# A change to a kernel

A Trainium2 kernel in Tile for eight cores. Each change is traced through the code before it is run; then its result is given, and at the end why.

## The inputs

From the reference program:

~~~python
kernel_name = 'mk_seq_postln_d2_jaxref_r8_36e66a'
~~~

The reference program's inputs, by name, type and shape, before any split over the cores:

~~~text
L0_attn_x: bfloat16 [4, 512, 512]
L0_attn_Wqkv: bfloat16 [512, 384]
L0_attn_bqkv: bfloat16 [384]
L0_attn_Wo: bfloat16 [128, 512]
L0_attn_bo: bfloat16 [512]
L0_ffn_gate_w: bfloat16 [2048, 512]
L0_ffn_gate_scale: bfloat16 [2048, 1]
L0_ffn_up_w: bfloat16 [2048, 512]
L0_ffn_up_scale: bfloat16 [2048, 1]
L0_ffn_down_w: bfloat16 [512, 2048]
L0_ffn_down_scale: bfloat16 [512, 1]
L1_attn_Wqkv: bfloat16 [512, 384]
L1_attn_bqkv: bfloat16 [384]
L1_attn_Wo: bfloat16 [128, 512]
L1_attn_bo: bfloat16 [512]
L1_ffn_w1: bfloat16 [1376, 512]
L1_ffn_w2: bfloat16 [1376, 512]
L1_ffn_w3: bfloat16 [512, 1376]
~~~

## The kernel

This version passes the check below.

~~~python
import math
import concourse.bass as bass
from concourse import mybir
from concourse.libnrt import PhysicalAddress, get_dma_mask_from_physical, logical_to_physical_core_id
from concourse.masks import make_identity
A = mybir.AluOpType
AF = mybir.ActivationFunctionType
AX = mybir.AxisListType
BF = mybir.dt.bfloat16
F32 = mybir.dt.float32
I16 = mybir.dt.int16
I32 = mybir.dt.int32
EIGHT = ("core_a", "core_b", "hbm")
NF4 = [-1.0, -0.6961928009986877, -0.5250730514526367, -0.39491748809814453, -0.28444138169288635,
       -0.18477343022823334, -0.09105003625154495, 0.0, 0.07958029955625534, 0.16093020141124725,
       0.24611230194568634, 0.33791524171829224, 0.44070982933044434, 0.5626170039176941,
       0.7229568362236023, 1.0]
BOUNDS = [(a + b) * 0.5 for a, b in zip(NF4[:-1], NF4[1:])]
NSCALE = 32766.0
def _bf(v):
    import numpy as np
    u = np.array([v], np.float32).view(np.uint32).astype(np.uint64)
    u = ((u + 0x7FFF + ((u >> 16) & 1)) >> 16) << 16
    return float(u.astype(np.uint32).view(np.float32)[0])
def _chain(codes):
    steps, acc = [], 0.0
    for c in codes:
        d = _bf(_bf(c) - acc)
        steps.append(d)
        acc = _bf(acc + d)
    return steps
def input_shard_spec():
    return {
        "L0_attn_x": (("core_a", "core_b"), None, None),
        "L0_ffn_gate_w": (EIGHT, None),
        "L0_ffn_gate_scale": (EIGHT, None),
        "L0_ffn_up_w": (EIGHT, None),
        "L0_ffn_up_scale": (EIGHT, None),
        "L0_ffn_down_w": (None, EIGHT),
        "L1_ffn_w1": (None, EIGHT),
        "L1_ffn_w2": (None, EIGHT),
        "L1_ffn_w3": (EIGHT, None),
    }
def kernel(tc, ins, outs):
    nc = tc.nc
    E = mybir.EngineType
    with tc.sbuf_pool(name="cst", bufs=1) as cp, tc.sbuf_pool(name="wk", bufs=2) as wk, tc.sbuf_pool(name="hp", bufs=1) as hp, \
            tc.psum_pool(name="ps", bufs=2) as ps, \
            tc.manual_schedule(engines={E.PE, E.Activation, E.DVE, E.Pool, E.SP}):
        _body(tc, nc, ins, outs, cp, wk, hp, ps)
def _body(tc, nc, ins, outs, cp, wk, hp, ps):
    V, S, P, T = nc.vector, nc.scalar, nc.gpsimd, nc.tensor
    out = outs[0][:, :, :].rearrange("b s d -> (b s) d")
    G = [list(range(8))]
    SC = 1.0 / math.sqrt(128.0)
    def ct(shape, dt, name):
        return cp.tile(shape, dt, name=name)
    def bank(tag, dt=F32):
        return ps.tile([128, 512] if dt == F32 else [128, 1024], dt, name=tag, tag=tag)
    xa = ct([128, 4, 512], BF, "xa")
    x_d = ins["L0_attn_x"][0, :, :].rearrange("(h p j) c -> p h (j c)", h=2, p=128, j=2)
    xv = xa[:].rearrange("p (h j) c -> p h (j c)", h=2)
    gud = ct([128, 3, 1024], BF, "gud")
    gw = gud[:, 0, :].rearrange("p (a b) -> p a b", a=2)
    uw = gud[:, 1, :].rearrange("p (a b) -> p a b", a=2)
    dw = gud[:, 2, :].rearrange("p (a b) -> p a b", a=4)
    wqkv = [ct([128, 4, 384], BF, f"wqkv{l}") for l in range(2)]
    wo = [ct([128, 512], BF, f"wo{l}") for l in range(2)]
    bqkv = [ct([128, 3], BF, f"bqkv{l}") for l in range(2)]
    bob = [ct([128, 512], BF, f"bob{l}") for l in range(2)]
    gsc = ct([128, 3, 4], BF, "gsc")
    nf = ct([128, 33, 64], BF, "nf")
    part = ct([128, 4], F32, "part")
    pall = [ct([128, 8, 2], F32, f"pall{h}") for h in range(2)]
    wz = ct([128, 128], BF, "wz")
    V.memset(wz[:], 0.0)
    def warm(n, tag="o"):
        pt = bank(tag)
        for _ in range(n):
            T.matmul(pt[:], lhsT=wz[:], rhs=wz[:].unsqueeze(1).to_broadcast([128, 4, 128]), start=True, stop=True)
    zero = ct([128, 1], F32, "zero")
    junk = ct([128, 1], BF, "junk")
    guT = [ct([128, 2, 4, 128], BF, f"guT{j}") for j in range(2)]
    guA = [ct([128, 8, 2, 4, 128], BF, f"guA{j}") for j in range(2)]
    dT = ct([128, 2, 512], BF, "dT")
    dA = ct([128, 8, 2, 512], BF, "dA")
    w12A = ct([128, 8, 1376], BF, "w12A")
    w3A = ct([128, 8, 11, 64], BF, "w3A")
    kv = ct([128, 512], BF, "kv")
    kvr = ct([128, 512], BF, "kvr")
    yo = [ct([128, 512], BF, f"yo{i}") for i in range(2)]
    g0 = guA[0][:].rearrange("p r m c h -> p (r m c h)")
    yA = [g0[:, 4096 * i:4096 * (i + 1)].rearrange("p (r d) -> p r d", r=8) for i in range(2)]
    shared = [*pall, guA[0], guA[1], dA, w12A, w3A, kvr]
    with tc.collective(replica_groups=G, shared_outs=[t[:] for t in shared], sems=13) as cc:
        P.memset(nf[:, 10:11, :], 0.0)
        P.memset(nf[:, 21:22, :], 0.0)
        P.memset(nf[:, 32:33, :], 0.0)
        P.memset(gsc[:, 0:2, 2:4], 0.0)
        w3T = ct([128, 11, 64], BF, "w3T")
        P.memset(w3T[96:128, 10, :], 0.0)
        mhalf = ct([128, 1], F32, "mhalf")
        P.memset(mhalf[:], -0.5)
        ident = ct([128, 128], BF, "ident")
        make_identity(nc, ident[:])
        ones = ct([128, 128], F32, "ones")
        P.memset(ones[:], 1.0)
        V.memset(zero[:], 0.0)
        V.memset(part[:, 3:4], 0.0)
        bqf = [ct([128, 3], F32, f"bqf{l}") for l in range(2)]
        sp = ct([128, 3, 4], F32, "sp")
        sn = ct([128, 3, 4], F32, "sn")
        def load_wqkv(l):
            nc.sync.dma_start(out=wqkv[l][:], in_=ins[f"L{l}_attn_Wqkv"][:, :].rearrange("(k p) f -> p k f", p=128))
        def load_wo(l):
            nc.sync.dma_start(out=wo[l][:], in_=ins[f"L{l}_attn_Wo"][:, :])
            nc.sync.dma_start(out=bob[l][:], in_=ins[f"L{l}_attn_bo"][:].unsqueeze(0).to_broadcast([128, 512]))
        def load_b(l, eng):
            with nc.allow_non_contiguous_dma(reason="small bias"):
                eng.dma_start(out=bqkv[l][:], in_=ins[f"L{l}_attn_bqkv"][:].rearrange("(k p) -> p k", p=128))
        nc.sync.dma_start(out=gw[:], in_=ins["L0_ffn_gate_w"][:, :].rearrange("(j p) d -> p j d", p=128))
        nc.sync.dma_start(out=uw[:], in_=ins["L0_ffn_up_w"][:, :].rearrange("(j p) d -> p j d", p=128))
        sp_pid = nc.sync.partition_id()
        half = sp_pid % 2
        nc.sync.dma_start(out=xv[:, 0:1, :], in_=x_d[:, bass.ds(half, 1), :])
        nc.sync.dma_start(out=xv[:, 1:2, :], in_=x_d[:, bass.ds(1 - half, 1), :])
        load_wqkv(0)
        nc.sync.dma_start(out=dw[:], in_=ins["L0_ffn_down_w"][:, :].rearrange("(b p) h -> p b h", p=128))
        with nc.allow_non_contiguous_dma(reason="small scales"):
            S.dma_start(out=gsc[:, 0, 0:2], in_=ins["L0_ffn_gate_scale"][:, :].rearrange("(j p) o -> p (j o)", p=128))
            S.dma_start(out=gsc[:, 1, 0:2], in_=ins["L0_ffn_up_scale"][:, :].rearrange("(j p) o -> p (j o)", p=128))
            S.dma_start(out=gsc[:, 2, 0:4], in_=ins["L0_ffn_down_scale"][:, :].rearrange("(j p) o -> p (j o)", p=128))
        load_b(0, S)
        load_wo(0)
        for w, key in ((0, "L1_ffn_w1"), (1, "L1_ffn_w2")):
            src = ins[key][:, :]
            nc.sync.dma_start(out=nf[:, 11 * w:11 * w + 10, :], in_=src[0:1280, :].rearrange("(p t) d -> p t d", t=10))
            nc.sync.dma_start(out=nf[0:96, 11 * w + 10, :], in_=src[1280:1376, :])
        w3f = ins["L1_ffn_w3"][:, :].rearrange("(pr two) h -> pr (two h)", two=2)
        for g in range(4):
            n = min(704, 2752 - 704 * g)
            nc.sync.dma_start(out=nf[32 * g:32 * g + 32, 22:33, :].rearrange("p a b -> p (a b)")[:, 0:n],
                              in_=w3f[:, 704 * g:704 * g + n])
        load_b(1, nc.sync)
        load_wqkv(1)
        load_wo(1)
        def evac_bias(dst, src, bias, eng):
            if eng == "s":
                S.activation(out=dst, in_=src, func=AF.Identity, bias=bias)
            else:
                V.tensor_scalar(out=dst, in0=src, scalar1=bias, scalar2=None, op0=A.add)
        def copy(dst, src, eng):
            if eng == "s":
                S.activation(out=dst, in_=src, func=AF.Copy)
            else:
                V.tensor_copy(dst, src)
        sems = list(cc.sems)
        def bcast(dst, src, rep, sizes=None):
            s = sems.pop(0)
            inc = cc.remote_dma_broadcast_einops(dst, src, remote_sem=s, repeat=rep, sizes=sizes)
            cc.wait_inc(s, inc, acquire=[dst])
        def peer(arm, rank):
            phys = logical_to_physical_core_id(arm.logical - arm.logical % 8 + rank, arm.node_id_4)
            return PhysicalAddress.from_phys(phys, node_id=arm.node_id_4), get_dma_mask_from_physical(arm.pa.phys, phys)
        def pair_swap(dst, src):
            s = sems.pop(0)
            for arm in tc.SwitchCoreId([mybir.EngineType.Pool]):
                pa, mask = peer(arm, arm.logical % 8 ^ 1)
                cc.remote_dma(dst, src, remote_sem=s, pid=pa.pnc, routing_id=pa.rid, dma_engine_mask=mask)
                cc.wait_inc(s, mask.bit_count(), acquire=[dst])
        def gather(dst, src):
            halves = [(range(1, 4), sems.pop(0)), (range(4, 8), sems.pop(0))]
            for arm in tc.SwitchCoreId([mybir.EngineType.Pool]):
                me = arm.logical % 8
                for ranks, s in halves:
                    if me in ranks:
                        pa, mask = peer(arm, 0)
                        cc.remote_dma(dst[:, me, :], src, remote_sem=s, pid=pa.pnc, routing_id=pa.rid, dma_engine_mask=mask)
                    if not me:
                        n = sum(peer(arm, r)[1].bit_count() for r in ranks)
                        cc.wait_inc(s, n, acquire=[dst[:, ranks[0]:ranks[-1] + 1, :]])
        am = ct([128, 33], F32, "am")
        rv = ct([128, 33], F32, "rv")
        actq = []
        def fillA(n):
            for _ in range(n):
                if actq:
                    actq.pop(0)()
        def absmax(c):
            s = slice(11 * c, 11 * c + 11)
            V.tensor_reduce(out=am[:, s], in_=nf[:, s, :], axis=AX.X, op=A.max, apply_absolute_value=True)
            V.tensor_scalar(out=rv[:, s], in0=am[:, s], scalar1=1e-30, scalar2=1.0 / NSCALE, op0=A.max, op1=A.mult)
            V.reciprocal(rv[:, s], rv[:, s])
        nis, done = {}, [0, 0, 0]
        def scale_in(c):
            nis[c] = wk.tile([128, 704], I16, name="ni")
            def one(t):
                S.activation(out=nis[c][:, t * 64:(t + 1) * 64], in_=nf[:, 11 * c + t, :], func=AF.Copy, scale=rv[:, 11 * c + t:11 * c + t + 1])
                done[c] += 1
            actq.extend([lambda t=t: one(t) for t in range(11)])
        NEG = list(zip(range(6, -1, -1), _chain(NF4[6::-1])))
        POS = list(zip(range(7, 15), _chain(NF4[8:])))
        halfsum = {}
        def nf4():
            nacc = pacc = None
            while done[0] < 11:
                fillA(1)
            for k in range(8):
                if k == 4:
                    absmax(2)
                    yield 1000
                if k < 7:
                    i, d = NEG[k]
                    t = wk.tile([128, 704], BF, name="nt", bufs=5)
                    V.tensor_scalar(out=t[:], in0=nis[0][:], scalar1=BOUNDS[i] * NSCALE, scalar2=d, op0=A.is_le, op1=A.mult)
                    if nacc is None:
                        nacc = t
                    else:
                        a2 = wk.tile([128, 704], BF, name="na")
                        P.tensor_tensor(out=a2[:], in0=nacc[:], in1=t[:], op=A.add)
                        nacc = a2
                    yield 255
                i, d = POS[k]
                t = wk.tile([128, 704], BF, name="pa") if pacc is None else wk.tile([128, 704], BF, name="pt", bufs=1)
                V.tensor_scalar(out=t[:], in0=nis[0][:], scalar1=BOUNDS[i] * NSCALE, scalar2=d, op0=A.is_gt, op1=A.mult)
                if pacc is None:
                    pacc = t
                    yield 255
                else:
                    a2 = wk.tile([128, 704], BF, name="pa")
                    V.tensor_tensor(out=a2[:], in0=pacc[:], in1=t[:], op=A.add)
                    pacc = a2
                    yield 750
            halfsum["sum"] = sm = wk.tile([128, 704], BF, name="nsum", bufs=1)
            P.tensor_tensor(out=sm[:], in0=pacc[:], in1=nacc[:], op=A.add)
        def nf4_join():
            sm = halfsum["sum"]
            def one(t):
                S.activation(out=wq[0][:, t, :], in_=sm[:, t * 64:(t + 1) * 64], func=AF.Copy, scale=am[:, t:t + 1])
            actq.extend([lambda t=t: one(t) for t in range(11)])
        masks = {1: [], 2: []}
        steps = [(i, d, A.is_le) for i, d in zip(range(6, -1, -1), _chain(NF4[6::-1]))]
        steps += [(i, d, A.is_gt) for i, d in zip(range(7, 15), _chain(NF4[8:]))]
        total = {1: 6, 2: 6}
        accs = {}
        slots = []
        def dead():
            xTf, xaf, wqf = (a[:].rearrange("p a b -> p (a b)") for a in (xT, xa, wqkv[0]))
            gf = gud[:].rearrange("p a b -> p (a b)")
            slots.extend(gf[:, 704 * k:704 * (k + 1)] for k in range(4))
            slots.extend(a[:, 704 * k:704 * (k + 1)] for a in (xTf, xaf, wqf) for k in range(2))
        def mask_steps(c, pairs, quads):
            while done[c] < 11:
                fillA(1)
            first, pairsum = None, []
            for n, (i, d, op) in enumerate(steps):
                while not slots:
                    yield 1 << 30
                t = slots.pop(0)
                V.tensor_scalar(out=t, in0=nis[c][:], scalar1=BOUNDS[i] * NSCALE, scalar2=d, op0=op, op1=A.mult)
                yield 255
                if n >= 2 * pairs:
                    masks[c].append(t)
                elif first is None:
                    first = t
                else:
                    V.tensor_tensor(out=first, in0=first, in1=t, op=A.add)
                    pairsum.append(first)
                    if len(pairsum) == 2 and quads:
                        a, b = pairsum
                        P.tensor_tensor(out=a, in0=a, in1=b, op=A.add)
                        slots.append(b)
                        masks[c].append(a)
                        pairsum.clear()
                        quads -= 1
                    elif not quads:
                        masks[c].append(pairsum.pop())
                    slots.append(t)
                    first = None
                    yield 435
        def accumulate(c, n):
            for _ in range(n):
                if c not in accs:
                    accs[c] = [bank("u"), bank("g"), 0] if c == 1 else [bank("o"), bank("tp"), 0]
                acc = accs[c]
                k = acc[2]
                acc[2] += 1
                while not masks[c]:
                    fill(1)
                t = masks[c].pop(0)
                T.matmul(acc[0][:], lhsT=ident[:], rhs=t[:, 0:512], start=k == 0, stop=k == total[c] - 1)
                T.matmul(acc[1][:, 0:192], lhsT=ident[:], rhs=t[:, 512:704], start=k == 0, stop=k == total[c] - 1)
                slots.append(t)
        def scaled(c, h):
            a, b = ((0, 8), (8, 11))[h]
            V.tensor_tensor(out=wq[c][:, a:b, :], in0=blocks(accs[c][h][:, 0:(b - a) * 64]),
                            in1=am[:, 11 * c + a:11 * c + b].unsqueeze(2).to_broadcast([128, b - a, 64]), op=A.mult)
        wq = [ct([128, 11, 64], BF, f"wq{c}") for c in range(3)]
        w3q = wq[2]
        wT = {}
        def finish12(c, t0, n, tag):
            if t0 == 0:
                wT[c] = wk.tile([64, 1376], BF, name="wT")
            pt = bank(tag, BF)
            cols = 0
            for t in range(t0, t0 + n):
                r = 128 if t < 10 else 96
                T.transpose(pt[0:64, cols:cols + r], wq[c][0:r, t, :], ident[0:r, 0:r])
                cols += r
            S.activation(out=wT[c][:, t0 * 128:t0 * 128 + cols], in_=pt[0:64, 0:cols], func=AF.Copy)
        def trans12(c, tag="tp"):
            finish12(c, 0, 8, tag)
            finish12(c, 8, 3, tag)
        def send12(c):
            bcast(w12A[:, 4 * c:4 * c + 4, :], wT[c][:], "R (i q) f -> S (R q) i f", {"i": 4, "q": 16})
        def scatter3():
            wT[2] = w3o = wk.tile([64, 1376], BF, name="wT")
            w3qf = w3q[:].rearrange("p a b -> p (a b)")
            for g, f0, n, odd, h0 in ((0, 0, 704, 0, 0), (1, 0, 672, 0, 704), (1, 672, 32, 1, 0), (2, 0, 704, 1, 32), (3, 0, 640, 1, 736)):
                nc.sync.dma_start(out=w3o[odd:64:2, h0:h0 + n], in_=w3qf[32 * g:32 * g + 32, f0:f0 + n])
        def finish3():
            pt = bank("tp", BF)
            w3o = wT[2]
            w3p = w3o[:, 0:1280].rearrange("o (p t) -> o t p", t=10)
            for t in range(11):
                if t < 10:
                    T.transpose(pt[:, t * 64:(t + 1) * 64], w3p[:, t, :], ident[0:64, 0:64])
                else:
                    T.transpose(pt[0:96, t * 64:(t + 1) * 64], w3o[:, 1280:1376], ident[0:64, 0:64])
            S.activation(out=w3T[:, 0:10, :].rearrange("p a b -> p (a b)"), in_=pt[:, 0:640], func=AF.Copy)
            S.activation(out=w3T[0:96, 10, :], in_=pt[0:96, 640:704], func=AF.Copy)
            bcast(w3A[:].rearrange("p r t o -> p r (t o)"), w3T[:].rearrange("p t o -> p (t o)"), "R p f -> S p R f")
        def nf4_all():
            yield from nf4()
            dead()
            yield from mask_steps(1, 7, 2)
            yield from mask_steps(2, 7, 2)
        gen = nf4_all()
        def fill(budget):
            while budget > 0:
                c = next(gen, None)
                if c is None:
                    return
                budget -= c
        def blocks(t):
            return t.rearrange("p (a b) -> p a b", b=64)
        def flat(t):
            return t.rearrange("p a b -> p (a b)")
        scr = hp.tile([128, 1024], BF, name="da")
        S.activation(out=scr[:], in_=flat(gw[:]), func=AF.Abs, accum_out=part[:, 0:1])
        V.tensor_reduce(out=part[:, 1:2], in_=flat(uw[:]), axis=AX.X, op=A.add, apply_absolute_value=True)
        bcast(pall[0][:], part[:, 0:2], "R p k -> S p R k")
        V.tensor_copy(sp[:], gsc[:])
        V.tensor_scalar(out=sn[:], in0=gsc[:], scalar1=-1.0, scalar2=None, op0=A.mult)
        V.tensor_copy(bqf[0][:], bqkv[0][:])
        xT = ct([128, 4, 512], BF, "xT")
        warm(10)
        pts = [bank("tp", BF) for _ in range(2)]
        for h in range(2):
            for c in range(4):
                for k in range(2 * h, 2 * h + 2):
                    T.transpose(pts[c // 2][:, (c % 2) * 512 + k * 128: (c % 2) * 512 + (k + 1) * 128], xa[:, k, c * 128:(c + 1) * 128], ident[:])
            if h == 0:
                warm(3)
        for c in range(4):
            copy(xT[:, c, :], pts[c // 2][:, (c % 2) * 512:(c % 2 + 1) * 512], "vs"[c % 2])
        KT = ct([128, 512], BF, "KT0")
        QT = [ct([128, 256], BF, f"QT{l}") for l in range(2)]
        V0 = ct([128, 4, 128], BF, "V0")
        qp, kp = bank("u"), bank("g")
        for c in range(4):
            T.matmul(kp[:], lhsT=wqkv[0][:, c, 128:256], rhs=xT[:, c, :], start=c == 0, stop=c == 3)
            T.matmul(qp[:, 0:256], lhsT=wqkv[0][:, c, 0:128], rhs=xT[:, c, 0:256], start=c == 0, stop=c == 3)
        red = ct([128, 4], F32, "red")
        thr = ct([128, 2, 3], F32, "thr")
        k7 = 0.7 / (2048.0 * 512.0)
        def threshold_sum(h, n):
            V.tensor_reduce(out=red[:, 2 * h:2 * h + 2], in_=pall[h][:].rearrange("p r k -> p k r"), axis=AX.X, op=A.add)
            tp = bank("o")
            T.matmul(tp[:, 0:n], lhsT=ones[:], rhs=red[:, 2 * h:2 * h + n], start=True, stop=True)
            return tp
        def threshold_scale(tp, h, n):
            V.tensor_scalar(out=thr[:, 0, 2 * h:2 * h + n], in0=tp[:, 0:n], scalar1=k7, scalar2=None, op0=A.mult)
            V.tensor_scalar(out=thr[:, 1, 2 * h:2 * h + n], in0=tp[:, 0:n], scalar1=-k7, scalar2=None, op0=A.mult)
        threshold_scale(threshold_sum(0, 2), 0, 2)
        def ternary(dst_p, dst_n, src, m, col):
            V.tensor_scalar(out=dst_p, in0=src, scalar1=thr[:, 0, m:m + 1], scalar2=sp[:, m, col:col + 1], op0=A.is_gt, op1=A.mult)
            V.tensor_scalar(out=dst_n, in0=src, scalar1=thr[:, 1, m:m + 1], scalar2=sn[:, m, col:col + 1], op0=A.is_lt, op1=A.mult)
        tern = {}
        def gu_tern(j, m):
            a = wk.tile([128, 512], BF, name="ta")
            b = wk.tile([128, 512], BF, name="tb")
            ternary(a[:], b[:], (gw, uw)[m][:, j, :], m, j)
            tern[j, m] = a, b
        def gu_trans(j, m):
            a, b = tern[j, m]
            pt = bank("tp")
            for c in range(4):
                T.matmul(pt[:, c * 128:(c + 1) * 128], lhsT=a[:, c * 128:(c + 1) * 128], rhs=ident[:], start=True, stop=False)
                T.matmul(pt[:, c * 128:(c + 1) * 128], lhsT=b[:, c * 128:(c + 1) * 128], rhs=ident[:], start=False, stop=True)
            S.activation(out=guT[j][:, m, :, :].rearrange("p a b -> p (a b)"), in_=pt[:], func=AF.Copy)
        def gu_send(j):
            bcast(guA[j][:].rearrange("p r m c h -> p r (m c h)"), guT[j][:].rearrange("p m c h -> p (m c h)"),
                  "R p f -> S p R f")
        da = hp.tile([128, 4, 256], BF, name="da")
        db = hp.tile([128, 4, 256], BF, name="db")
        def d_tern(b4):
            ternary(da[:, b4, :], db[:, b4, :], dw[:, b4, :], 2, b4)
        def d_trans():
            for j in range(2):
                pt = bank("tp")
                for b4 in range(4):
                    T.matmul(pt[:, b4 * 128:(b4 + 1) * 128], lhsT=da[:, b4, j * 128:(j + 1) * 128], rhs=ident[:], start=True, stop=False)
                    T.matmul(pt[:, b4 * 128:(b4 + 1) * 128], lhsT=db[:, b4, j * 128:(j + 1) * 128], rhs=ident[:], start=False, stop=True)
                S.activation(out=dT[:, j, :], in_=pt[:], func=AF.Copy)
            bcast(dA[:].rearrange("p r j o -> p r (j o)"), dT[:].rearrange("p j o -> p (j o)"), "R p f -> S p R f")
        def bias_row(l, tag):
            bp = bank(tag)
            T.matmul(bp[:], lhsT=bqkv[l][:, 2:3].to_broadcast([128, 128]), rhs=wo[l][:], start=True, stop=False)
            T.matmul(bp[:], lhsT=ident[:], rhs=bob[l][:], start=False, stop=True)
            b = ct([128, 512], F32, f"bo{l}")
            S.activation(out=b[:], in_=bp[:], func=AF.Copy)
            return b
        def score_mm(l, i, keys):
            sc = bank("o")
            n = 512 // len(keys)
            for h, kh in enumerate(keys):
                T.matmul(sc[:, h * n:(h + 1) * n], lhsT=QT[l][:, i * 128:(i + 1) * 128], rhs=kh, start=True, stop=True)
            return sc
        def softmax(sc, i):
            nm = wk.tile([128, 1], F32, name=f"nm{i}")
            mx = wk.tile([128, 1], F32, name=f"mx{i}")
            V.tensor_reduce(out=mx[:], in_=sc[:], axis=AX.X, op=A.max)
            V.tensor_scalar(out=nm[:], in0=mx[:], scalar1=-SC, scalar2=None, op0=A.mult)
            pr = hp.tile([128, 512], BF, name=f"pr{i}")
            sm = wk.tile([128, 1], F32, name=f"sm{i}")
            S.activation(out=pr[:], in_=sc[:], func=AF.Exp, bias=nm[:], scale=SC, accum_out=sm[:])
            return pr, sm
        def probsT(pr, i, eng):
            pt = bank("tp", BF)
            for k in range(4):
                T.transpose(pt[:, k * 128:(k + 1) * 128], pr[:, k * 128:(k + 1) * 128], ident[:])
            pT = hp.tile([128, 4, 128], BF, name=f"pT{i}")
            copy(pT[:].rearrange("p a b -> p (a b)"), pt[:, 0:512], eng)
            return pT
        def pv(i, pT, vals, eng):
            op = bank("u")
            for k in range(4):
                T.matmul(op[:, 0:128], lhsT=vals(k), rhs=pT[:, k, :], start=k == 0, stop=k == 3)
            oT = wk.tile([128, 128], BF, name=f"oT{i}")
            copy(oT[:], op[:, 0:128], eng)
            return oT
        def proj_o(l, oT):
            wp = bank("g")
            T.matmul(wp[:], lhsT=oT[:], rhs=wo[l][:], start=True, stop=True)
            return wp
        def pv_wo(l, i, pT, vals, eng):
            return proj_o(l, pv(i, pT, vals, eng))
        def residual(wp, sm, xb, i):
            ri = wk.tile([128, 1], F32, name=f"ri{i}")
            V.reciprocal(ri[:], sm[:])
            y = hp.tile([128, 512], F32, name=f"y{i}")
            V.scalar_tensor_tensor(out=y[:], in0=wp[:], scalar=ri[:], in1=xb[:, i, :], op0=A.mult, op1=A.add)
            return y
        def layernorm(y, dst, i, view=lambda a: a, mid=lambda: None):
            st = wk.tile([128, 6], F32, name=f"st{i}")
            V.bn_stats(out=st[:], in_=y[:])
            mv = wk.tile([128, 2], F32, name=f"mv{i}")
            V.bn_aggr(out=mv[:], in_=st[:])
            ve = wk.tile([128, 1], F32, name=f"ve{i}")
            V.tensor_scalar(out=ve[:], in0=mv[:, 1:2], scalar1=1e-5, scalar2=None, op0=A.add)
            rs = wk.tile([128, 1], F32, name=f"rs{i}")
            P.tensor_tensor(out=rs[:], in0=ve[:], in1=mhalf[:], op=A.pow)
            mid()
            V.tensor_scalar(out=dst, in0=view(y[:]), scalar1=mv[:, 0:1], scalar2=rs[:], op0=A.subtract, op1=A.mult)
        def transposed(src, dst, i, eng):
            pt = bank("tp", BF)
            for c in range(4):
                T.transpose(pt[:, c * 128:(c + 1) * 128], src[:, c * 128:(c + 1) * 128], ident[:])
            copy(dst[:, :, i * 128:(i + 1) * 128], pt[:, 0:512].rearrange("p (a b) -> p a b", a=4), eng)
        def gate(tiles, gl, xTt, n0=0, nt=256):
            gp = bank("g")
            mm_tiles(gp, tiles, gl, xTt, n0, nt)
            rows, N = tiles[0][1], len(tiles) * nt
            sg = wk.tile([128, 512], BF, name="sg")
            S.activation(out=sg[0:rows, 0:N], in_=gp[0:rows, 0:N], func=AF.Silu)
            return sg
        def mm_tiles(dst, tiles, wl, xTt, n0, nt):
            rows = tiles[0][1]
            for n, (t, _) in enumerate(tiles):
                for c in range(4):
                    T.matmul(dst[0:rows, n * nt:(n + 1) * nt], lhsT=wl(t, c, rows), rhs=xTt[:, c, n0:n0 + nt],
                             start=c == 0, stop=c == 3)
        def up(sg, tiles, ul, xTt, hid, n0=0, nt=256):
            pt = bank("u")
            mm_tiles(pt, tiles, ul, xTt, n0, nt)
            (t, rows), N = tiles[0], len(tiles) * nt
            V.tensor_tensor(out=hid[0:rows, t:t + len(tiles), n0:n0 + nt], in0=pt[0:rows, 0:N].rearrange("p (a b) -> p a b", b=nt),
                            in1=sg[0:rows, 0:N].rearrange("p (a b) -> p a b", b=nt), op=A.mult)
        evac_bias(QT[0][:], qp[:, 0:256], bqf[0][:, 0:1], "v")
        evac_bias(KT[:], kp[:], bqf[0][:, 1:2], "s")
        bo0 = bias_row(0, "u")
        for m in range(2):
            gu_tern(0, m)
        xb = hp.tile([128, 2, 512], F32, name="xb", tag="xb")
        for i in range(2):
            P.tensor_tensor(out=xb[:, i, :], in0=xa[:, i, :], in1=bo0[:], op=A.add)
        sc0 = score_mm(0, 0, [KT[:]])
        sc1 = score_mm(0, 1, [KT[:]])
        gu_trans(0, 0)
        pr0, sm0 = softmax(sc0, 0)
        vp = bank("g")
        for k in range(4):
            for c in range(4):
                T.matmul(vp[:, k * 128:(k + 1) * 128], lhsT=xT[:, c, k * 128:(k + 1) * 128],
                         rhs=wqkv[0][:, c, 256:384], start=c == 0, stop=c == 3)
        gu_trans(0, 1)
        gu_send(0)
        pr1, sm1 = softmax(sc1, 1)
        V.tensor_copy(V0[:].rearrange("p a b -> p (a b)"), vp[:])
        pT0 = probsT(pr0, 0, "v")
        pT1 = probsT(pr1, 1, "s")
        warm(1, "g")
        wp0 = pv_wo(0, 0, pT0, lambda k: V0[:, k, :], "v")
        scr2 = hp.tile([128, 1024], BF, name="db")
        S.activation(out=scr2[:], in_=flat(dw[:]), func=AF.Abs, accum_out=part[:, 2:3])
        wp1 = pv_wo(0, 1, pT1, lambda k: V0[:, k, :], "s")
        S.activation(out=junk[:], in_=zero[:], func=AF.Silu)
        bcast(pall[1][:], part[:, 2:4], "R p k -> S p R k")
        x1 = ct([128, 2, 512], BF, "x1")
        x1T = hp.tile([128, 4, 256], BF, name="x1T", tag="xTt")
        y0 = residual(wp0, sm0, xb, 0)
        layernorm(y0, x1[:, 0, :], 0, mid=lambda: gu_tern(1, 0))
        warm(6)
        gu_trans(1, 0)
        transposed(x1[:, 0, :], x1T, 0, "s")
        dps = {}
        def residual_mm(i, src):
            dps[i] = bank("o")
            T.matmul(dps[i][:], lhsT=ident[:], rhs=src, start=True, stop=False)
        y1 = residual(wp1, sm1, xb, 1)
        tp = threshold_sum(1, 1)
        residual_mm(0, x1[:, 0, :])
        def mid1():
            threshold_scale(tp, 1, 1)
            gu_tern(1, 1)
        layernorm(y1, x1[:, 1, :], 1, mid=mid1)
        absmax(0)
        scale_in(0)
        hid = hp.tile([128, 16, 256], BF, name="hid", tag="hid")
        budgets = [0, 0, 1500, 1500, 1500, 1500, 1500, 1500]
        def gu0(j, i, after=(lambda: None,) * 2):
            for t, f in zip((8 * j, 8 * j + 4), after):
                tl = [(t + k, 128) for k in range(4)]
                sg = gate(tl, lambda t, c, r: guA[t // 8][:, t % 8, 0, c, :], x1T, i * 128, 128)
                up(sg, tl, lambda t, c, r: guA[t // 8][:, t % 8, 1, c, :], x1T, hid, i * 128, 128)
                f()
                fill(budgets.pop(0))
                fillA(5)
        def gu1_trans():
            gu_trans(1, 1)
            gu_send(1)
            transposed(x1[:, 1, :], x1T, 1, "s")
            residual_mm(1, x1[:, 1, :])
            for b4 in range(3):
                d_tern(b4)
        def d_rest():
            d_tern(3)
            absmax(1)
            scale_in(1)
        gu0(0, 0, (gu1_trans, d_rest))
        gu0(0, 1)
        d_trans()
        gu0(1, 0)
        bo1 = bias_row(1, "tp")
        gu0(1, 1)
        V.tensor_copy(bqf[1][:], bqkv[1][:])
        x2 = ct([128, 2, 512], BF, "x2")
        x2T = hp.tile([128, 4, 256], BF, name="x2T", tag="xTt")
        kvb = {}
        def down0(i):
            dp = dps[i]
            for t in range(16):
                T.matmul(dp[:], lhsT=hid[:, t, i * 128:(i + 1) * 128], rhs=dA[:, t % 8, t // 8, :], start=False, stop=t == 15)
            return dp
        def ln2(dp, i):
            layernorm(dp, x2[:, i, :], i, mid=lambda: fill(750 if not i else 500))
        def kv_proj(i, eng):
            s = slice(i * 128, (i + 1) * 128)
            kp = bank("g")
            for c in range(4):
                T.matmul(kp[:, 0:128], lhsT=wqkv[1][:, c, 128:256], rhs=x2T[:, c, s], start=c == 0, stop=c == 3)
            evac_bias(kv[:, s], kp[:, 0:128], bqf[1][:, 1:2], "s")
            vp = bank("u")
            for c in range(4):
                T.matmul(vp[:, 0:128], lhsT=x2T[:, c, s], rhs=wqkv[1][:, c, 256:384], start=c == 0, stop=c == 3)
            copy(kv[:, 256 + i * 128:384 + i * 128], vp[:, 0:128], eng)
        def q_proj(i):
            s = slice(i * 128, (i + 1) * 128)
            qp = bank("g")
            for c in range(4):
                T.matmul(qp[:, 0:128], lhsT=wqkv[1][:, c, 0:128], rhs=x2T[:, c, s], start=c == 0, stop=c == 3)
            evac_bias(QT[1][:, s], qp[:, 0:128], bqf[1][:, 0:1], "s")
        S.activation(out=junk[:], in_=zero[:], func=AF.Exp)
        dp0 = down0(0)
        nf4_join()
        scale_in(2)
        fillA(len(actq))
        ln2(dp0, 0)
        dp1 = down0(1)
        transposed(x2[:, 0, :], x2T, 0, "s")
        trans12(0)
        kv_proj(0, "s")
        q_proj(0)
        fillA(len(actq))
        xb1 = hp.tile([128, 2, 512], F32, name="xb1", tag="xb")
        P.tensor_tensor(out=xb1[:, 0, :], in0=x2[:, 0, :], in1=bo1[:], op=A.add)
        fill(1000)
        accumulate(1, 2)
        ln2(dp1, 1)
        fill(500)
        transposed(x2[:, 1, :], x2T, 1, "v")
        accumulate(1, 2)
        fill(500)
        kv_proj(1, "v")
        pair_swap(kvr[:], kv[:])
        q_proj(1)
        accumulate(1, 2)
        send12(0)
        P.tensor_tensor(out=xb1[:, 1, :], in0=x2[:, 1, :], in1=bo1[:], op=A.add)
        fill(700)
        keys = [kv[:, 0:256], kvr[:, 0:256]]
        vals = lambda k: (kv, kvr)[k // 2][:, 256 + (k % 2) * 128:384 + (k % 2) * 128]
        pr0, sm0 = softmax(score_mm(1, 0, keys), 0)
        pr1, sm1 = softmax(score_mm(1, 1, keys), 1)
        scaled(1, 0)
        scaled(1, 1)
        warm(6, "g")
        pT0 = probsT(pr0, 0, "v")
        pT1 = probsT(pr1, 1, "s")
        fill(600)
        op0 = pv(0, pT0, vals, "v")
        fill(255)
        accumulate(2, 1)
        op1 = pv(1, pT1, vals, "v")
        wp0 = proj_o(1, op0)
        wp1 = proj_o(1, op1)
        trans12(1, "u")
        S.activation(out=junk[:], in_=zero[:], func=AF.Silu)
        x3 = ct([128, 2, 4, 8, 16], BF, "x3")
        x3T = hp.tile([128, 4, 256], BF, name="x3T", tag="xTt")
        p3 = lambda a: a.rearrange("p (R j q) -> p R j q", R=8, j=4)
        hid1 = hp.tile([128, 11, 256], BF, name="hid1", tag="hid")
        y0 = residual(wp0, sm0, xb1, 0)
        layernorm(y0, x3[:, 0].rearrange("p j R q -> p R j q"), 0, p3, mid=lambda: fill(500))
        accumulate(2, 1)
        send12(1)
        transposed(x3[:, 0].rearrange("p j R q -> p (j R q)"), x3T, 0, "s")
        residual_mm(0, x3[:, 0].rearrange("p j R q -> p R j q"))
        y1 = residual(wp1, sm1, xb1, 1)
        layernorm(y1, x3[:, 1].rearrange("p j R q -> p R j q"), 1, p3, mid=lambda: fill(500))
        fill(9000)
        def gu1(i, mids):
            g1 = lambda tl: (gate(tl, lambda t, c, r: w12A[:, c, t * 128:t * 128 + r], x3T, i * 128, 128), tl)
            u1 = lambda sg, tl: up(sg, tl, lambda t, c, r: w12A[:, 4 + c, t * 128:t * 128 + r], x3T, hid1, i * 128, 128)
            a = g1([(t, 128) for t in range(0, 4)])
            mids.pop(0)()
            b = g1([(t, 128) for t in range(4, 8)])
            mids.pop(0)()
            u1(*a)
            mids.pop(0)()
            u1(*b)
            mids.pop(0)()
            u1(*g1([(8, 128), (9, 128)]))
            u1(*g1([(10, 96)]))
        outv = out.rearrange("(r p j) d -> p r j d", r=8, p=128, j=2)
        def down1(i):
            dp = dps[i]
            for t in range(11):
                r = 128 if t < 10 else 96
                T.matmul(dp[:], lhsT=hid1[0:r, t, i * 128:(i + 1) * 128], rhs=w3A[0:r, :, t, :], start=False, stop=t == 10)
            layernorm(dp, yo[i][:], i)
            gather(yA[i], yo[i][:])
            with tc.If(sp_pid == 0):
                nc.sync.dma_start(out=outv[:, 0, i, :], in_=yo[i][:])
                nc.sync.dma_start(out=outv[:, 1:4, i, :], in_=yA[i][:, 1:4, :])
                nc.sync.dma_start(out=outv[:, 4:8, i, :], in_=yA[i][:, 4:8, :])
        def acc3():
            accumulate(2, 4)
            scaled(2, 0)
            scaled(2, 1)
            scatter3()
        def x3T1():
            transposed(x3[:, 1].rearrange("p j R q -> p (j R q)"), x3T, 1, "s")
            residual_mm(1, x3[:, 1].rearrange("p j R q -> p R j q"))
        idle = lambda: None
        gu1(0, [idle, acc3, x3T1, idle])
        finish3()
        gu1(1, [idle] * 4)
        down1(0)
        down1(1)
~~~

## The check

Each version is built for the chip and then run in the instruction-level simulator with its race detector on. The run must end, and the outputs must be finite and agree with the reference within bounds. A version can fail by a data race, a semaphore race, a deadlock, NaN or inf, wrong values, a read of memory that it has not written, or a refusal by the build. The simulator fills memory that was never written with NaN and refuses most reads of bytes that still belong to an earlier tile. Tile gives a tile its slot at its first write; tiles of one tag take their slots in the order in which the code first writes them, while other ready work may be reordered; a deadlock over slots is found when the kernel is built.

## Change 1, to the kernel above

~~~diff
--- before.py
+++ after.py
@@ -313,22 +313,22 @@
             finish12(c, 8, 3, tag)
         def send12(c):
             bcast(w12A[:, 4 * c:4 * c + 4, :], wT[c][:], "R (i q) f -> S (R q) i f", {"i": 4, "q": 16})
-        def scatter3():
-            wT[2] = w3o = wk.tile([64, 1376], BF, name="wT")
+        def finish3():
+            pt = bank("tp", BF)
+            ptv = pt[:, 0:704].rearrange("p (t two pr) -> p t two pr", pr=32, two=2)
             w3qf = w3q[:].rearrange("p a b -> p (a b)")
             for g, f0, n, odd, h0 in ((0, 0, 704, 0, 0), (1, 0, 672, 0, 704), (1, 672, 32, 1, 0), (2, 0, 704, 1, 32), (3, 0, 640, 1, 736)):
-                nc.sync.dma_start(out=w3o[odd:64:2, h0:h0 + n], in_=w3qf[32 * g:32 * g + 32, f0:f0 + n])
-        def finish3():
-            pt = bank("tp", BF)
-            w3o = wT[2]
-            w3p = w3o[:, 0:1280].rearrange("o (p t) -> o t p", t=10)
-            for t in range(11):
-                if t < 10:
-                    T.transpose(pt[:, t * 64:(t + 1) * 64], w3p[:, t, :], ident[0:64, 0:64])
-                else:
-                    T.transpose(pt[0:96, t * 64:(t + 1) * 64], w3o[:, 1280:1376], ident[0:64, 0:64])
-            S.activation(out=w3T[:, 0:10, :].rearrange("p a b -> p (a b)"), in_=pt[:, 0:640], func=AF.Copy)
-            S.activation(out=w3T[0:96, 10, :], in_=pt[0:96, 640:704], func=AF.Copy)
+                s = slice(32 * g, 32 * g + 32)
+                f, h = f0, h0
+                while f < f0 + n:
+                    p = h % 128
+                    m = min({0: 128, 32: 32, 64: 64, 96: 32}[p], f0 + n - f)
+                    T.transpose(ptv[p:p + m, h // 128, odd, :], w3qf[s, f:f + m], ident[s, s])
+                    f, h = f + m, h + m
+            w3v = w3T[:].rearrange("p t (pr two) -> p t two pr", two=2)
+            for two in range(2):
+                S.activation(out=w3v[:, 0:10, two, :], in_=ptv[:, 0:10, two, :], func=AF.Copy)
+            S.activation(out=w3v[0:96, 10, :, :], in_=ptv[0:96, 10, :, :], func=AF.Copy)
             bcast(w3A[:].rearrange("p r t o -> p r (t o)"), w3T[:].rearrange("p t o -> p (t o)"), "R p f -> S p R f")
         def nf4_all():
             yield from nf4()
@@ -392,13 +392,13 @@
             b = wk.tile([128, 512], BF, name="tb")
             ternary(a[:], b[:], (gw, uw)[m][:, j, :], m, j)
             tern[j, m] = a, b
-        def gu_trans(j, m):
+        def gu_trans(j, m, eng="s"):
             a, b = tern[j, m]
             pt = bank("tp")
             for c in range(4):
                 T.matmul(pt[:, c * 128:(c + 1) * 128], lhsT=a[:, c * 128:(c + 1) * 128], rhs=ident[:], start=True, stop=False)
                 T.matmul(pt[:, c * 128:(c + 1) * 128], lhsT=b[:, c * 128:(c + 1) * 128], rhs=ident[:], start=False, stop=True)
-            S.activation(out=guT[j][:, m, :, :].rearrange("p a b -> p (a b)"), in_=pt[:], func=AF.Copy)
+            copy(guT[j][:, m, :, :].rearrange("p a b -> p (a b)"), pt[:], eng)
         def gu_send(j):
             bcast(guA[j][:].rearrange("p r m c h -> p r (m c h)"), guT[j][:].rearrange("p m c h -> p (m c h)"),
                   "R p f -> S p R f")
@@ -509,19 +509,19 @@
         sc1 = score_mm(0, 1, [KT[:]])
         gu_trans(0, 0)
         pr0, sm0 = softmax(sc0, 0)
+        gu_trans(0, 1, "v")
+        gu_send(0)
         vp = bank("g")
         for k in range(4):
             for c in range(4):
                 T.matmul(vp[:, k * 128:(k + 1) * 128], lhsT=xT[:, c, k * 128:(k + 1) * 128],
                          rhs=wqkv[0][:, c, 256:384], start=c == 0, stop=c == 3)
-        gu_trans(0, 1)
-        gu_send(0)
+        S.activation(out=V0[:].rearrange("p a b -> p (a b)"), in_=vp[:], func=AF.Copy)
         pr1, sm1 = softmax(sc1, 1)
-        V.tensor_copy(V0[:].rearrange("p a b -> p (a b)"), vp[:])
         pT0 = probsT(pr0, 0, "v")
+        op0 = pv(0, pT0, lambda k: V0[:, k, :], "v")
         pT1 = probsT(pr1, 1, "s")
-        warm(1, "g")
-        wp0 = pv_wo(0, 0, pT0, lambda k: V0[:, k, :], "v")
+        wp0 = proj_o(0, op0)
         scr2 = hp.tile([128, 1024], BF, name="db")
         S.activation(out=scr2[:], in_=flat(dw[:]), func=AF.Abs, accum_out=part[:, 2:3])
         wp1 = pv_wo(0, 1, pT1, lambda k: V0[:, k, :], "s")
@@ -538,8 +538,8 @@
         def residual_mm(i, src):
             dps[i] = bank("o")
             T.matmul(dps[i][:], lhsT=ident[:], rhs=src, start=True, stop=False)
+        tp = threshold_sum(1, 1)
         y1 = residual(wp1, sm1, xb, 1)
-        tp = threshold_sum(1, 1)
         residual_mm(0, x1[:, 0, :])
         def mid1():
             threshold_scale(tp, 1, 1)
@@ -641,7 +641,6 @@
         fill(600)
         op0 = pv(0, pT0, vals, "v")
         fill(255)
-        accumulate(2, 1)
         op1 = pv(1, pT1, vals, "v")
         wp0 = proj_o(1, op0)
         wp1 = proj_o(1, op1)
@@ -653,7 +652,6 @@
         hid1 = hp.tile([128, 11, 256], BF, name="hid1", tag="hid")
         y0 = residual(wp0, sm0, xb1, 0)
         layernorm(y0, x3[:, 0].rearrange("p j R q -> p R j q"), 0, p3, mid=lambda: fill(500))
-        accumulate(2, 1)
         send12(1)
         transposed(x3[:, 0].rearrange("p j R q -> p (j R q)"), x3T, 0, "s")
         residual_mm(0, x3[:, 0].rearrange("p j R q -> p R j q"))
@@ -686,16 +684,14 @@
                 nc.sync.dma_start(out=outv[:, 1:4, i, :], in_=yA[i][:, 1:4, :])
                 nc.sync.dma_start(out=outv[:, 4:8, i, :], in_=yA[i][:, 4:8, :])
         def acc3():
-            accumulate(2, 4)
+            accumulate(2, 6)
             scaled(2, 0)
             scaled(2, 1)
-            scatter3()
         def x3T1():
             transposed(x3[:, 1].rearrange("p j R q -> p (j R q)"), x3T, 1, "s")
             residual_mm(1, x3[:, 1].rearrange("p j R q -> p R j q"))
         idle = lambda: None
-        gu1(0, [idle, acc3, x3T1, idle])
-        finish3()
+        gu1(0, [idle, acc3, x3T1, finish3])
         gu1(1, [idle] * 4)
         down1(0)
         down1(1)
~~~

### Trace

1. Hunks in order.
- `scatter3` is deleted. `finish3` now transposes straight from `w3qf` (partitions 32g..32g+31) into one "tp" bank viewed as `ptv`, then makes three ScalarE copies into `w3T`. The third "wT" tile and five SP DMAs go.
- `gu_trans` gains `eng`, so the `guT` evacuation may run on VectorE.
- Layer 0 attention: `gu_trans(0, 1, "v")` and `gu_send(0)` precede the V projection, `V0` is evacuated by ScalarE, `warm(1, "g")` goes, and `pv` is split from `proj_o`.
- `threshold_sum(1, 1)` precedes `residual(wp1...)`.
- Two `accumulate(2, 1)` calls go and `acc3` does `accumulate(2, 6)`. The "o" and "tp" banks of `accs[2]` are first written later.
- `finish3` becomes the fourth mid of `gu1(0)`.

2. New transposes, ranges. For g=0, h runs 0..640 in steps of 128, with m=128 five times and then m=64 at p=0. For g=1 even, h=704 gives p=64, m=64; 768, 896, 1024 and 1152 give m=128; 1280 gives p=0, m=96. g=1 odd: f=672, h=0, m=32. g=2: h=32 (p=32, m=32), 64 (p=64, m=64), 128..512 (m=128), 640 (m=96). g=3: h=736 (p=96, m=32), 768..1152 (m=128), 1280 (m=96). Every p is a key of the dict. Both parities cover h=0..1375, so `ptv[0:96, 10]` is fully written before it is read.

3. Operand legality. `in_` is [32, m], `ident[s, s]` is a diagonal 32×32 identity block on the same partitions, and the output is [m, 32] bf16. Each run of 32 two-byte elements starts on a 4-byte boundary and is even, which the Trainium skill's PSUM page requires for transposed 2-byte data to land at its own address. The tile has 704 of 1024 bf16 columns, one bank. Start partitions are 0/32/64/96. No fault in the operands.

4. Do different row tiles collide in one bank? Row groups 0, 32, 64 and 96 all write `pt`. The skill's PSUM page says different row tiles must not access one bank at the same time, with the collision measured per bank × quadrant. At the changes of g the neighbours are disjoint: g=0 ends on partitions 0..63 and g=1 starts on 64..127; g=1 ends on 0..31 and g=2 starts on 32..63; g=2 ends on 0..95 and g=3 starts on 96..127. The next transpose of the new row group does return to the earlier quadrants, for example g=1 at h=768 over 0..127, only two instructions after g=0's h=640. TensorE queue order alone does not separate row tiles of one tiling mode. This remains a possible conflict, dependent on timing.

5. Column order within a tile. `ptv` column is t·64 + two·32 + pr, and `w3v` views `w3T` as t·64 + pr·2 + two. Row o of w3 is 2·pr + two by `"(pr two) h -> pr (two h)"`. The o order agrees.

6. Which hidden index sits at partition p, tile t? The new code writes `ptv[p:p+m, h // 128, odd, :]` with p = h % 128 from consecutive columns `w3qf[s, f:f + m]`. So `w3T[p, t]` holds hidden h = 128t + p. The deleted code used `w3o[:, 0:1280].rearrange("o (p t) -> o t p", t=10)`, so `w3T[p, t]` held h = 10p + t for t<10.

7. Which order does the consumer use? w1 and w2 are loaded by `src[0:1280, :].rearrange("(p t) d -> p t d", t=10)`, so `nf[p, t]` is hidden row 10p + t. `finish12` transposes `wq[c][0:r, t, :]` into columns t·128 + p of `wT`, and `gate`/`up` read `w12A[:, c, t * 128:t * 128 + r]`. Hence `hid1[p, t]` is hidden unit 10p + t. No hunk touches that load or `finish12`.

8. Meeting point: `down1` multiplies `hid1[0:r, t, ...]` by `w3A[0:r, :, t, :]`. At p=1, t=0 the activation is hidden 10 while the weight is hidden 1. At p=5, t=3 they are 53 and 389. At t=10 both are 1280+p and agree. For t<10 nearly all of the 1280 products pair the wrong units. All values are finite, and the layer-1 FFN sum is wrong on every schedule.

9. Could the w3 side hide a compensating permutation? `w3f` keeps h in natural order: group g takes flat columns 704g.., and the (g, f0, h0) table turns them into natural h (g=1: 704..1375, then row two=1 from 0). The NF4 steps are elementwise and `am` is per 64-block of columns, so neither moves columns. `bcast` with "R p f -> S p R f" keeps p and f. Nothing undoes step 8.

10. Slots of "o". Order now: `dps[0]`, `accs[2][0]`, then `dps[1]` in `x3T1`. `dps[0]` lives until `down1(0)`. Would `dps[1]` wait for it? Strict rotation would, but the base already opens `accs[1]` on "g" and then writes two more "g" banks (`kv_proj(1)`, `q_proj(1)`) before `scaled(1, 1)`. It builds, so any freed slot serves. `scaled(2, 0)` frees the accumulator's slot first.

11. Mask slots. Ten exist. The six chunk-1 masks are returned by three `accumulate(1, 2)` calls before chunk 2 is wanted in full. Chunk 2 leaves 2 quads + 3 pairs + 1 = 6, plus at most a few temporaries, so `fill(9000)` does not starve and `accumulate(2, 6)` meets `total[2]` = 6 with correct start and stop flags.

12. Layer 0 moves. `op0` is written by `pv` before `proj_o`. `V0` is written by ScalarE before `pv` reads it. `guT[0]` has both halves written before `gu_send(0)`. `bcast` calls pop `sems` in the same order. `threshold_sum(1, 1)` follows the `wait_inc` on `pall[1]`; its "o" bank is still taken before `dps[0]`. These are tracked tile dependencies.

13. Weighing. The bank conflict of step 4 is possible and rests on PE timing with quadrants arranged apart at each boundary. The hidden-order mismatch of steps 6 to 8 is certain. The residual in `dps` dilutes the error, but a scrambled FFN contraction should exceed the bounds. The forecast is finite, wrong outputs.

Verdict before the run: it gives wrong values (chance of passing: 8 in 100).

### Result

The version failed with a data race.

~~~text
concourse.bass_interp.WorkerRaceCondition: Worker process crashed during simulation: 1 (exit code 1), 2 (exit code 1), 3 (exit code 1), 4 (exit code 1), 5 (exit code 1), 6 (exit code 1), 7 (exit code 1), 8 (exit code 1)
Worker 1 raised bass_rust.PsumBankConflict: PSUM bank conflict (core 0): PE WRITE(tp_2333) and the earlier PE WRITE(tp_2333) both use PSUM bank 2, partitions 0-31, and nothing orders them: the earlier instruction is PE instruction #1230 and engine PE is only synchronized with PE instructions through #1146. PSUM collision: two Tensor Engine matmuls from different row tiles (stationary operands at SBUF partitions 0 and 32, tiling mode 32x128) write the same PSUM bank quadrant (partitions 0-127 and 0-127) without ordering. The PE array runs different row tiles of one tiling mode concurrently; on  [cut]
Prior Instruction I-2338 :  PE Matmult out=[dt.bfloat16@tp_2333_set+256:[[1024, 128], [1, 32]]] in=[dt.bfloat16@ident_150_set:[[128, 32], [1, 32]], dt.bfloat16@wq2_193_set+512:[[704, 32], [1, 128]]] start_tensor_calc=True stop_tensor_calc=True is_transpose=True tile_size=(32, 128) tile_position=(0, 0) ldweights=False  layer=timed_kernel
Current Instruction I-2341 :  PE Matmult out=[dt.bfloat16@tp_2333_set+384:[[1024, 128], [1, 32]]] in=[dt.bfloat16@ident_150_set+4128:[[128, 32], [1, 32]], dt.bfloat16@wq2_193_set+22592:[[704, 32], [1, 128]]] start_tensor_calc=True stop_tensor_calc=True is_transpose=True tile_size=(32, 128) tile_position=(32, 0) ldweights=False  layer=timed_kernel
Prior Instruction Traceback:
File "kernel.py", line 50, in kernel
_body(tc, nc, ins, outs, cp, wk, hp, ps)
File "kernel.py", line 694, in _body
gu1(0, [idle, acc3, x3T1, finish3])
File "kernel.py", line 671, in gu1
mids.pop(0)()
~~~

## Trying a fix

Step 4 found it: I-2338 (stationary at SBUF partition 0) and I-2341 (partition 32) write tp_2333, bank 2, unordered. The repair tried here keeps every write on one row tile. Steps 6 to 8 hold a second fault, cured at the w1/w2 load. The message is cut after "on".

~~~diff
--- before.py
+++ after.py
@@ -135,5 +135,5 @@
         for w, key in ((0, "L1_ffn_w1"), (1, "L1_ffn_w2")):
             src = ins[key][:, :]
-            nc.sync.dma_start(out=nf[:, 11 * w:11 * w + 10, :], in_=src[0:1280, :].rearrange("(p t) d -> p t d", t=10))
+            nc.sync.dma_start(out=nf[:, 11 * w:11 * w + 10, :], in_=src[0:1280, :].rearrange("(t p) d -> p t d", p=128))
             nc.sync.dma_start(out=nf[0:96, 11 * w + 10, :], in_=src[1280:1376, :])
         w3f = ins["L1_ffn_w3"][:, :].rearrange("(pr two) h -> pr (two h)", two=2)
@@ -315,6 +315,6 @@
             bcast(w12A[:, 4 * c:4 * c + 4, :], wT[c][:], "R (i q) f -> S (R q) i f", {"i": 4, "q": 16})
         def finish3():
-            pt = bank("tp", BF)
-            ptv = pt[:, 0:704].rearrange("p (t two pr) -> p t two pr", pr=32, two=2)
+            pts3 = [bank("tp") for _ in range(2)]
+            ptv = [a[:, 0:w].rearrange("p (t two pr) -> p t two pr", pr=32, two=2) for a, w in zip(pts3, (512, 192))]
             w3qf = w3q[:].rearrange("p a b -> p (a b)")
             for g, f0, n, odd, h0 in ((0, 0, 704, 0, 0), (1, 0, 672, 0, 704), (1, 672, 32, 1, 0), (2, 0, 704, 1, 32), (3, 0, 640, 1, 736)):
@@ -324,10 +324,12 @@
                     p = h % 128
                     m = min({0: 128, 32: 32, 64: 64, 96: 32}[p], f0 + n - f)
-                    T.transpose(ptv[p:p + m, h // 128, odd, :], w3qf[s, f:f + m], ident[s, s])
+                    t = h // 128
+                    T.matmul(ptv[t // 8][p:p + m, t % 8, odd, :], lhsT=w3qf[:, f:f + m], rhs=ident[:, s], start=True, stop=True)
                     f, h = f + m, h + m
             w3v = w3T[:].rearrange("p t (pr two) -> p t two pr", two=2)
             for two in range(2):
-                S.activation(out=w3v[:, 0:10, two, :], in_=ptv[:, 0:10, two, :], func=AF.Copy)
-            S.activation(out=w3v[0:96, 10, :, :], in_=ptv[0:96, 10, :, :], func=AF.Copy)
+                S.activation(out=w3v[:, 0:8, two, :], in_=ptv[0][:, :, two, :], func=AF.Copy)
+                S.activation(out=w3v[:, 8:10, two, :], in_=ptv[1][:, 0:2, two, :], func=AF.Copy)
+            S.activation(out=w3v[0:96, 10, :, :], in_=ptv[1][0:96, 2, :, :], func=AF.Copy)
             bcast(w3A[:].rearrange("p r t o -> p r (t o)"), w3T[:].rearrange("p t o -> p (t o)"), "R p f -> S p R f")
         def nf4_all():
~~~

All 128 rows are now contracted and `ident[:, s]` selects the group, so every write comes from one row tile and queue order suffices. Unselected rows are finite, the `nf` tail being zeroed. fp32 output takes 512 + 192 columns, two "tp" banks, both free after `scaled(2, 1)` and `x3T1`. The new load puts unit 128t + p in both operands of `down1`. The narrow output column tiles and a fault the race hid are the main risks. Chance of passing: 85 in 100.

The patched version passed the check.

The run confirms that the detector accepts the one-row-tile matmuls and that the outputs agree; the patched version was not run on a chip. The patch cures the fault and keeps the direct path without `scatter3`. It gives up the single bf16 bank and the 2-byte transposes, takes a second "tp" bank, makes five copies of three, and cuts the w1/w2 reads to 64-element runs. No run tested the load hunk alone. Keeping every write on one row tile is not the only repair: row tiles whose writes go to separate banks, or are explicitly ordered, do not collide either.

## Why change 1 failed

The deciding rule, in the message and in the Trainium skill's PSUM page, is that TensorE queue order does not separate different row tiles of one tiling mode writing one bank quadrant. Before the change, `scatter3` gathered the rows into `w3o`, and each transpose took all 64 of its partitions, so all came from one row tile.

The second fault follows from another rule: both operands of a contraction must carry the same unit at each partition and tile. The deleted view with `t=10` kept w3 in the order of the w1/w2 load.

The skill reports error 1004, or silently wrong sums, for two TensorE writes from different row tiles of one tiling mode into one bank × quadrant, measured on silicon. This kernel on a chip: not run.

The trace in hindsight. Step 4 reached the right lines, and even `h=768`, but closed as "a possible conflict, dependent on timing". Step 13 therefore ranked it below the hidden-order fault. The check asks whether anything orders the two writes, not whether they overlap in time. The loop puts no wait between `g`=0 and `g`=1, so the report was due on every schedule. It also comes before any output is compared.

Step 4's remark that neighbours "At the changes of g" are disjoint covers adjacent instructions only, as the step itself went on to show. The error was step 13's reliance on "quadrants arranged apart at each boundary". The reported pair, `h`=512 and `h`=768, is three instructions apart. Step 3 holds: the conflict lies between two writes, not in the operands of one.

Steps 6 to 8 hold on recount. The patched version does not have that fault, since it loads w1 and w2 with `"(t p) d -> p t d"`. Wrong values from the failing version were never seen, because the simulator stopped first.

To carry over. When a change makes transposes or matmuls read their operands from slices that start at different partitions, list row tile, bank and quadrants for every pair of writes, not just neighbours. Two row tiles of one tiling mode on a shared bank quadrant need explicit ordering, because queue order is not enough; otherwise give them separate banks or use one row tile.
